# A change to a kernel

A Trainium2 kernel in raw Bass. Each change is traced through the code before it is run; then its result is given, and at the end why.

## The inputs

The reference program's inputs, by name, type and shape:

~~~text
x: float32 [1, 2048, 256]
ctx_1024: float32 [1, 1601, 256]
_lenS2: int32 [1]
L0_xattn_ln_g: float32 [256]
L0_xattn_ln_b: float32 [256]
L0_xattn_Wq: float32 [256, 1024]
L0_xattn_bq: float32 [1024]
L0_xattn_Wk: float32 [256, 1024]
L0_xattn_bk: float32 [1024]
L0_xattn_Wv: float32 [256, 1024]
L0_xattn_bv: float32 [1024]
L0_xattn_Wo: float32 [1024, 256]
L0_xattn_bo: float32 [256]
L0_ffn_gate_w: float32 [8, 256]
L0_ffn_w1: float32 [8, 512, 256]
L0_ffn_w2: float32 [8, 256, 512]
L0_ffn_w3: float32 [8, 512, 256]
~~~

## The kernel

This version passes the check below. Parts that the changes do not touch are left out, as marked.

~~~python
from contextlib import ExitStack
import concourse.bass as bass
from concourse import mybir
P = 128
F32 = mybir.dt.float32
BF16 = mybir.dt.bfloat16
I32 = mybir.dt.int32
U32 = mybir.dt.uint32
ALU = mybir.AluOpType
ACT = mybir.ActivationFunctionType
AX_X = mybir.AxisListType.X
S, D, H, HD = 2048, 256, 16, 64
L = 1601
E, FF = 8, 512
EPS = 1e-5
DT = D // P
KT = -(-L // P)
LP = KT * P
ST = S // P
PAIRS = H // 2
QC = 512
CH = S // QC
QT = QC // P
VW = 2 * HD + 1
# ... lines 25 to 29 left out
WC = 2 * DT * FF + FT * D
MT = (2 * S + E * (P - 1)) // P
KEY_TILES = (10, 11, 12, 13)
class Plan:
    def __init__(self, kt):
# ... lines 35 to 48 left out
        self.block_parts = QT * len(self.parts)
# ... lines 50 to 55 left out
    def parts_of(self, s):
# ... lines 57 to 59 left out
        ahead, at = (2, 0) if m == self.groups - 1 else (1, m + 1)
        return [(i + ahead, n // len(self.parts), n % len(self.parts)) for n in self.parts_at[at]]
# ... lines 62 to 75 left out
def for_key_count(engine, length, program):
    count = engine.value_load(length)
    def choose(plans):
# ... lines 79 to 81 left out
        with engine.If(count <= plans[0] * P):
# ... lines 83 to 86 left out
def need(eng, sem, index, per, count, least=0):
    if isinstance(index, int):
        if per * index + count > 0:
            eng.wait_ge(sem, per * index + count)
    else:
        assert per * least + count > 0
        eng.wait_ge(sem, index * per + count)
def hi_half(ap):
    return ap.bitcast(BF16)
def build(nc, x, ctx_in, length, g, b, w_pairs, b_pairs, bv_pairs, wo, bo, gate, w_exp, rope, keypos, consts, out):
    o_dram = nc.dram_tensor("attention_out", [S, H * HD], F32, kind="Internal").ap()
    x_slots = nc.dram_tensor("expert_inputs", [MT * P, 2 * D], BF16, kind="Internal").ap()
    y_slots = nc.dram_tensor("expert_outputs", [MT * P, D], F32, kind="Internal").ap()
    with ExitStack() as whole:
        def sem(name):
            return whole.enter_context(nc.semaphore(name))
        def maker(stack):
            def sb(name, shape, dt=F32):
                return stack.enter_context(nc.sbuf_tensor(name, shape, dt))
# ... lines 106 to 108 left out
        sb, _ = maker(whole)
        cst = sb("cst", [P, 2 * P + KT + E + E * E + ST + MT])
        zeroed = sem("slots_zeroed")
# ... lines 112 to 115 left out
        with ExitStack() as upto_attend:
# ... lines 117 to 123 left out
            invalid = sb("invalid", [P, LP], BF16)
            validc = sb("validc", [P, KT])
            prepare(nc, sem, maker, locals())
            attend(nc, sem, maker, locals())
        experts(nc, sem, maker, locals())
def prepare(nc, sem, maker, have):
    x, ctx_in, length, g, b, x_slots, zeroed = (have[k] for k in ("x", "ctx_in", "length", "g", "b", "x_slots", "zeroed"))
    rope, keypos, consts, cst = (have[k] for k in ("rope", "keypos", "consts", "cst"))
    XH, XL, CHI, CLO, ropeq, ropek, invalid, validc, ident_b, eps_col, ident = (have[k] for k in (
        "XH", "XL", "CHI", "CLO", "ropeq", "ropek", "invalid", "validc", "ident_b", "eps_col", "ident"))
    NT = KT + ST
    with ExitStack() as ctx:
        sb, pb = maker(ctx)
        zeros = sb("zeros", [P, 2 * D], BF16)
        Z = sb("Z", [P, NT, D])
        keyb = sb("keyb", [P, LP])
        valid = sb("valid", [P, LP])
        len_i = sb("len_i", [P, 1], I32)
# ... lines 142 to 170 left out
        with nc.Block() as block:
            @block.sync
            def _(sp):
                full = (L // P) * P
                sp.dma_start(Z[:, 0:L // P, :], ctx_in[0, 0:full, :].rearrange("(t p) d -> p t d", p=P)).then_inc(ctx_loaded, 16)
                sp.wait_ge(tail_clear, 1)
                sp.dma_start(Z[0:L - full, KT - 1, :], ctx_in[0, full:L, :]).then_inc(ctx_loaded, 16)
                sp.dma_start(Z[:, KT:NT, :], x[0].rearrange("(t p) d -> p t d", p=P)).then_inc(x_loaded, 16)
                sp.dma_start(ropeq[:], rope.rearrange("c p s -> p c s")).then_inc(rope_loaded, 16)
                sp.wait_ge(zeros_made, 1)
                sp.dma_start(x_slots.rearrange("(t p) c -> p t c", p=P),
                             zeros[:].unsqueeze(1).to_broadcast([P, MT, 2 * D])).then_inc(zeroed, 16)
                sp.wait_ge(zeroed, 16)
            @block.scalar
            def _(act):
                act.dma_start(cst[:], consts).then_inc(small_loaded, 16)
                act.dma_start(len_i[:], length.partition_broadcast(P)).then_inc(small_loaded, 16)
                act.dma_start(gb[:, 0, :], g.rearrange("(c p) -> p c", p=P), allow_slow_non_contiguous=True).then_inc(small_loaded, 16)
                act.dma_start(gb[:, 1, :], b.rearrange("(c p) -> p c", p=P), allow_slow_non_contiguous=True).then_inc(small_loaded, 16)
                act.dma_start(keyb[:], keypos.partition_broadcast(P)).then_inc(small_loaded, 16)
                act.wait_ge(consts_made, 1)
                for r, (a, z) in enumerate(((0, NT), (KT, NT))):
# ... lines 193 to 195 left out
                for n, (hi, lo, d, t, k, at) in enumerate(turns):
# ... lines 197 to 204 left out
            def _(dve):
# ... lines 206 to 211 left out
                dve.tensor_scalar(valid[:], keyb[:], len_f[:, 0:1], None, ALU.is_lt).then_inc(valid_made, 1)
                dve.tensor_scalar(invalid[:], keyb[:], len_f[:, 0:1], None, ALU.is_ge)
                dve.tensor_scalar(validc[:], cst[:, P:P + KT], len_f[:, 0:1], None, ALU.is_lt)
                for r, (a, z) in enumerate(((0, NT), (KT, NT))):
# ... lines 216 to 230 left out
                    for t in range(a, z):
                        ins = dve.tensor_scalar(Z[:, t, :], Z[:, t, :], mv[:, r, t, 0:1], rstd[:, r, t:t + 1],
                                                ALU.subtract, ALU.mult)
                    ins.then_inc(normed, 1)
                for n, (hi, lo, d, t, k, at) in enumerate(turns):
                    dve.wait_ge(hi_made, n + 1)
                    dve.tensor_tensor(lo[:, d, t * P:(t + k) * P], T32[:, n % 2, 0:k * P],
                                      hi[:, d, t * P:(t + k) * P], ALU.subtract).then_inc(lo_made, 1)
            @block.gpsimd
            def _(pool):
                pool.memset(zeros[:], 0.0).then_inc(zeros_made, 1)
                pool.wait_ge(valid_made, 1)
                pool.wait_ge(rope_loaded, 16)
                for c in range(2):
                    pool.tensor_tensor(ropek[:, c, :], ropeq[:, c, 0:LP], valid[:], ALU.mult)
            @block.tensor
            def _(pe):
                pe.wait_ge(small_loaded, 80)
                pe.wait_ge(normed, 1)
                for n, (hi, lo, d, t, k, at) in enumerate(turns):
                    if at and turns[n - 1][5] == 0:
# ... lines 252 to 254 left out
                    for j in range(k):
                        ins = pe.transpose(tp[n % NB][:, j, :], Z[:, at + t + j, d * P:(d + 1) * P], ident)
                    ins.then_inc(turned, 1)
def attend(nc, sem, maker, have):
    XH, XL, CHI, CLO, ropeq, ropek, invalid, validc, ident_b = (have[k] for k in (
        "XH", "XL", "CHI", "CLO", "ropeq", "ropek", "invalid", "validc", "ident_b"))
    w_pairs, b_pairs, bv_pairs, o_dram = (have[k] for k in ("w_pairs", "b_pairs", "bv_pairs", "o_dram"))
    length = have["length"].unsqueeze(0)
    with ExitStack() as ctx:
        sb, pb = maker(ctx)
# ... lines 265 to 325 left out
        def body(program, loop_engine):
            with loop_engine.Fori(0, PAIRS - 1) as p:
                program(p, False)
            program(PAIRS - 1, True)
        with nc.Block() as block:
            @block.tensor
            def _(pe):
                def program(pl):
# ... lines 334 to 383 left out
                    def times_v(p, s):
# ... lines 385 to 394 left out
                        for j, (n, t) in enumerate(pl.tiles_of(s)):
                            hi = hi_half(prob[:, s % PRING, j, :])
                            for qt in range(QT):
                                at = (qt % 2) * VW
# ... lines 399 to 406 left out
                    def slot(p, s, last):
# ... lines 408 to 424 left out
                    pe.sem_inc(pv_done, PRING)
# ... lines 426 to 438 left out
            def _(act):
                def program(pl):
                    def load_weights(pair, least=0):
                        need(act, w_lo_made, pair, 1, 0, least)
                        act.dma_start(w32[:], w_pairs[bass.ds(pair, 1)].rearrange("a p k c n -> p (a k) c n")).then_inc(w_loaded, 16)
                        need(act, pj_read_act, pair, QK_UNITS, 0, least)
                        act.dma_start(bqk[:], b_pairs[bass.ds(pair, 1)].rearrange("a p k -> p (a k)")).then_inc(w_loaded, 16)
                        need(act, v_masked, pair, pl.v_units, 0, least)
                        act.dma_start(bvb[:], bv_pairs[bass.ds(pair, 1)].rearrange("a c -> (a c)").partition_broadcast(P)).then_inc(w_loaded, 16)
# ... lines 448 to 495 left out
                    def slot(p, s, last):
# ... lines 497 to 514 left out
                    act.sem_inc(exp_done, 2)
                    act.sem_inc(o_copied, 1)
# ... lines 517 to 526 left out
            def _(dve):
                def program(pl):
                    def cosines(pair, u, least=0):
# ... lines 530 to 532 left out
                        dve.tensor_tensor(by_cos[:, 0:n], q32[:, u % 2, 0:n], (ropeq, ropek)[kind][:, 0, cols], ALU.mult).then_inc(cos_done, 1)
                    def turn(pair, u, least=0):
                        kind, cols, n = pl.unit_block(u)
                        need(dve, cos_done, pair, QK_UNITS, u + 1, least)
                        need(dve, sin_done, pair, QK_UNITS, u + 1, least)
                        need(dve, qk_lo_made, pair, QK_UNITS, u - 1, least)
                        if kind == 0:
                            dve.tensor_tensor(turned[:, u % 2, 0:n], by_cos[:, 0:n], by_sin[:, 0:n], ALU.add).then_inc(turn_done, 1)
                            return
                        dve.tensor_tensor(turned_raw[:, 0:n], by_cos[:, 0:n], by_sin[:, 0:n], ALU.add).then_inc(raw_done, 1)
                        need(dve, raw_done, pair, 4, u - 4 + 1, least)
                        if u == 4:
                            dve.tensor_copy(key0[:], turned_raw[:, 0:1]).then_inc(key0_made, 1)
                            need(dve, key0_made, pair, 1, 1, least)
                        dve.scalar_tensor_tensor(out=turned[:, u % 2, 0:n], in0=invalid[:, cols], scalar=key0[:, 0:1],
                                                 in1=turned_raw[:, 0:n], op0=ALU.mult, op1=ALU.add).then_inc(turn_done, 1)
                    def v_mask(pair, v, least=0):
# ... lines 550 to 553 left out
                        dve.tensor_tensor(v32[:, 0:n, :], pj[:, 0:n * P].rearrange("p (t c) -> p t c", t=n),
                                          bvb[:].unsqueeze(1).to_broadcast([P, n, P]), ALU.add).then_inc(pj_read_dve, 1)
                        need(dve, pj_read_dve, pair, pl.v_units, v + 1, least)
                        dve.tensor_tensor(v32m[:, 0:n, :], v32[:, 0:n, :],
                                          validc[:, ts[0]:ts[-1] + 1].unsqueeze(2).to_broadcast([P, n, P]), ALU.mult).then_inc(v_masked, 1)
                    def v_lo(pair, v, least=0):
                        ts = pl.v_tiles(v)
                        need(dve, v_hi_made, pair, pl.v_units, v + 1, least)
                        for a in range(2):
                            ins = dve.tensor_tensor(next_v[:, a, ts[0]:ts[-1] + 1, 0:HD], v32m[:, 0:len(ts), a * HD:(a + 1) * HD],
# ... lines 564 to 576 left out
                    def max_column(p, b_):
                        need(dve, part_read, p, BLOCKS * pl.block_parts, pl.block_parts * (b_ + 1) + 1)
                        need(dve, row_ready, p, BLOCKS, b_)
                        dve.tensor_reduce(max_col[:], part_max[:, b_ % 2, :, 0:len(pl.parts)], AX_X, ALU.max).then_inc(col_made, 1)
                    def low(p, s):
                        g = pl.gsize[s % pl.groups]
                        need(dve, exp_done, p, BLOCKS * pl.kt, pl.tiles_of(s)[-1][0] + 1 + 2)
                        dve.tensor_tensor(prob_lo[:, s % PRING, 0:g, :], prob[:, s % PRING, 0:g, :],
                                          hi_half(prob[:, s % PRING, 0:g, :])[:, :, 1::2], ALU.subtract).then_inc(lo_dve, 1)
# ... lines 586 to 588 left out
                    def slot(p, s, last):
# ... lines 590 to 608 left out
                    dve.sem_inc(part_read, 1)
# ... lines 610 to 626 left out
            def _(pool):
                def program(pl):
                    def split_weights(pair, least=0):
                        need(pool, w_hi_made, pair, 1, 1, least)
                        pool.tensor_tensor(w_lo[:], w32[:], w_hi[:], ALU.subtract).then_inc(w_lo_made, 1)
                    def sines(pair, u, least=0):
# ... lines 633 to 635 left out
                        pool.tensor_tensor(by_sin[:, 0:n], q32s[:, u % 2, 0:n], (ropeq, ropek)[kind][:, 1, cols], ALU.mult).then_inc(sin_done, 1)
                    def qk_lo(pair, u, least=0):
                        kind, cols, n = pl.unit_block(u)
                        need(pool, qk_hi_made, pair, QK_UNITS, u + 1, least)
                        pool.tensor_tensor(next_lo[kind][:, cols], turned[:, u % 2, 0:n], next_hi[kind][:, cols],
                                          ALU.subtract).then_inc(qk_lo_made, 1)
                    def low(p, s):
                        g = pl.gsize[s % pl.groups]
                        need(pool, exp_done, p, BLOCKS * pl.kt, pl.tiles_of(s)[-1][0] + 1 + 2)
                        pool.tensor_tensor(prob_lo[:, s % PRING, 0:g, :], prob[:, s % PRING, 0:g, :],
                                           hi_half(prob[:, s % PRING, 0:g, :])[:, :, 1::2], ALU.subtract).then_inc(lo_pool, 1)
# ... lines 647 to 651 left out
                    def output(p, i):
                        need(pool, rden_made, p, BLOCKS, i + 1)
                        pool.tensor_tensor(o_sum[:], o_raw[:, i % 2, :, 0:HD], o_raw[:, i % 2, :, HD:2 * HD], ALU.add).then_inc(o_summed, 1)
                        need(pool, o_summed, p, BLOCKS, i + 1)
                        need(pool, o_stored[i % 2], p, 16 * BLOCKS // 2, 16 * (i // 2 + 1))
                        pool.tensor_tensor(o_out[:, i % 2, :, :], o_sum[:], rden[:, i % 2, :].unsqueeze(2).to_broadcast([P, QT, HD]),
                                           ALU.mult).then_inc(o_made, 1)
                    def slot(p, s, last):
# ... lines 660 to 673 left out
                    pool.sem_inc(o_made, 2)
# ... lines 675 to 682 left out
            def _(sp):
                def program(pl):
# ... lines 685 to 697 left out
                    def load_k(pair, a):
                        need(sp, qk_lo_made, pair, QK_UNITS, 8, 0 if isinstance(pair, int) else 1)
# ... lines 700 to 704 left out
                    def load_v(pair, a):
                        need(sp, v_lo_made, pair, pl.v_units, pl.v_units, 0 if isinstance(pair, int) else 1)
                        sp.dma_start(VV[a][:, 0:pl.kt, :], next_v[:, a, 0:pl.kt, :]).then_inc(v_loaded[a], 16)
                    def store(p, i):
# ... lines 709 to 711 left out
                        sp.dma_start(rows[:, :, bass.ds(p * P + a * HD, HD)], o_out[:, i % 2, :, :]).then_inc(o_stored[i % 2], 16)
                    def pair(p, last):
                        for s in range(LAG, BLOCKS * pl.groups + LAG):
                            if s % pl.groups == 1 and s > pl.groups:
                                store(p, s // pl.groups - 1)
                            if last:
# ... lines 718 to 727 left out
                        if not last:
# ... lines 729 to 731 left out
                    for i in range(2):
                        sp.sem_inc(o_stored[i], 16)
# ... lines 734 to 740 left out
                    body(pair, sp)
                    for i in range(2):
                        sp.wait_ge(o_stored[i], 16 + 16 * PAIRS * BLOCKS // 2)
                for_key_count(sp, length, program)
def experts(nc, sem, maker, have):
    x, wo, bo, gate, w_exp, o_dram, out = (have[k] for k in ("x", "wo", "bo", "gate", "w_exp", "o_dram", "out"))
    ident, ident_b, eps_col, rank8, cst, x_slots, y_slots, zeroed = (have[k] for k in (
        "ident", "ident_b", "eps_col", "rank8", "cst", "x_slots", "y_slots", "zeroed"))
    with ExitStack() as both:
        sb, _ = maker(both)
        x1 = sb("x1", [P, ST, D])
        yrows = sb("yrows", [P, ST, 2 * D], BF16)
# ... lines 753 to 757 left out
def project_out(nc, sem, maker, have):
    x, wo, bo, gate, o_dram, ident, eps_col, x1, yrows, logits = (have[k] for k in (
        "x", "wo", "bo", "gate", "o_dram", "ident", "eps_col", "x1", "yrows", "logits"))
    w_exp, we_hi, we_lo = (have[k] for k in ("w_exp", "we_hi", "we_lo"))
    HALF = WC // 2
    J = H * HD // P
    with ExitStack() as ctx:
        sb, pb = maker(ctx)
# ... lines 766 to 768 left out
        wo32 = sb("wo32", [P, J, D])
        wo_hi = sb("wo_hi", [P, J, D], BF16)
        wo_lo = sb("wo_lo", [P, J, D], BF16)
        bob = sb("bob", [P, D])
# ... lines 773 to 777 left out
        normed = sb("normed2", [P, 2, D])
# ... lines 779 to 792 left out
            "yt_ready", "yf_made", "y_hi_made", "y_lo_made", "gp_ready", "gp_read"))
        we_loaded = [sem("we_loaded0"), sem("we_loaded1")]
# ... lines 795 to 801 stand in the diff
                sp.dma_start(wo32[:], wo.rearrange("(j p) d -> p j d", p=P)).then_inc(wo_loaded, 16)
                for t in range(ST):
# ... lines 804 to 807 left out
            def _(act):
                act.dma_start(x1[:], x[0].rearrange("(t p) d -> p t d", p=P)).then_inc(in_loaded, 16)
# ... lines 810 to 816 left out
                for step in range(STEPS):
                    t = step
                    if t < ST:
                        act.wait_ge(ot_ready, t + 1)
# ... lines 821 to 831 stand in the diff
                            act.wait_ge(gp_ready, t - 1)
                        act.activation(YF[:, t % 2, :, :], yt[:, 0:DT, :], ACT.Copy).then_inc(yf_made, 1)
                        act.activation(yrows[:, t, 0:D], normed[:, t % 2, :], ACT.Copy).then_inc(y_hi_made, 1)
                    n = step
# ... lines 836 to 843 left out
            def _(pool):
                pool.wait_ge(wo_hi_made, 1)
                pool.tensor_tensor(wo_lo[:], wo32[:], wo_hi[:], ALU.subtract).then_inc(wo_lo_made, 1)
                pool.wait_ge(in_loaded, 48)
                pool.tensor_tensor(x1[:], x1[:], bob[:].unsqueeze(1).to_broadcast([P, ST, D]), ALU.add).then_inc(bias_added, 1)
                for step in range(STEPS):
                    n = step
# ... lines 851 to 857 stand in the diff
            @block.vector
            def _(dve):
                for step in range(STEPS):
                    t = step
                    if t < ST:
# ... lines 863 to 869 stand in the diff
                        dve.wait_ge(wp_ready, t + 1)
                        dve.tensor_tensor(x1[:, t, :], wp[t % 2][:, 0:D], x1[:, t, :], ALU.add).then_inc(x1_made, 1)
                        dve.wait_ge(x1_made, t + 1)
# ... lines 873 to 879 stand in the diff
                        dve.wait_ge(rs_made, t + 1)
                        if t >= 2:
                            dve.wait_ge(yt_ready, t - 1)
# ... lines 883 to 889 stand in the diff
            @block.tensor
            def _(pe):
                for step in range(STEPS):
                    t = step
# ... lines 894 to 900 left out
                    t = step - 1
                    if 0 <= t < ST:
# ... lines 903 to 906 left out
                            pe.wait_ge(x1_made, t - 1)
                        steps = [(z, w, j) for j in range(J) for z, w in ((OH, wo_hi), (OH, wo_lo), (OL, wo_hi))]
# ... lines 909 to 915 stand in the diff
                            pe.wait_ge(yf_made, t)
# ... lines 917 to 923 stand in the diff
                            pe.wait_ge(gp_read, t)
                        for d in range(DT):
                            ins = pe.matmul(gp[:, 0:E], YF[:, t % 2, d, :], gate_sb[:, d, :], start=d == 0, stop=d == DT - 1)
                        ins.then_inc(gp_ready, 1)
def mixture(nc, sem, maker, have):
    out, x1, yrows, we_hi, we_lo, logits = (have[k] for k in ("out", "x1", "yrows", "we_hi", "we_lo", "logits"))
    cst, rank8, ident_b, x_slots, y_slots, zeroed = (have[k] for k in ("cst", "rank8", "ident_b", "x_slots", "y_slots", "zeroed"))
    at = P + KT + E
    rows_before = cst[:, at:at + P]
    experts_before = cst[:, at + P:at + P + E * E]
    multiples = cst[:, at + P + E * E:at + P + E * E + ST]
    tile_numbers = cst[:, at + P + E * E + ST:at + P + E * E + ST + MT]
# ... lines 936 to 942 stand in the diff
        pick = [sb(f"pick{i}", [P, ST, E]) for i in range(2)]
        top = sb("top", [P, 4, ST])
        ew = sb("ew", [P, 4, ST])
# ... lines 946 to 948 left out
        count = sb("count", [P, E])
        filled = sb("filled", [P, E, ST])
# ... lines 951 to 961 stand in the diff
        hid = sb("hid", [P, 2, FF])
# ... lines 963 to 969 stand in the diff
        pht = [pb(f"pht{i}", [P, 2, FT, P], BF16) for i in range(2)]
        py = [pb(f"py{i}", [P, 512]) for i in range(2)]
        pc = pb("pc", [P, 512])
# ... lines 973 to 978 stand in the diff
        silu_made = sem("silu_made")
        hid_made = sem("hid_made")
        hid_lo_made = sem("hid_lo_made")
        ht_ready = sem("ht_ready")
        ht_hi_made, ht_lo_made = sem("ht_hi_made"), sem("ht_lo_made")
# ... lines 984 to 990 stand in the diff
            with engine.Fori(0, TURNS) as q:
                program(q, range(1, TURN + 1), False)
            program(TURNS, range(1, MT - TURNS * TURN), True)
# ... lines 994 to 1001 stand in the diff
                    sp.dma_start(y_slots[bass.ds((q * TURN + i) * P, P), :], y_out[:, i % 2, :]).then_inc(y_stored[i % 2], 16)
                def turn(q, tiles_, last):
                    for j in tiles_:
                        if not last or j + 2 < tiles_.stop:
                            load(j + 2, q)
# ... lines 1007 to 1020 stand in the diff
            @block.scalar
            def _(act):
                def silu(i, q=0):
                    need(act, up1_ready, q, TURN, i + 1)
                    need(act, hid_made, q, TURN, i)
                    act.activation(act_s[:, i % 2, :], p1[:], ACT.Silu).then_inc(silu_made, 1)
                def results(i, q=0):
                    need(act, ht_ready, q, TURN, i + 1)
                    need(act, down_ready, q, TURN, i + 1)
                    act.activation(hT[:, i % 2, 0, :, :], pht[0][:, 0, :, :], ACT.Copy).then_inc(ht_hi_made, 1)
                    need(act, down_ready, q, TURN, i + 1 + 2)
                    need(act, y_stored[i % 2], q, 8 * TURN, 16 * (i // 2) + 16)
                    act.activation(y_out[:, i % 2, :], py[i % 2][:, 0:D], ACT.Copy).then_inc(y_made, 1)
                def turn(q, tiles_, last):
                    for j in tiles_:
                        silu(j, q)
                        results(j - 1, q)
                act.sem_inc(y_made, 2)
                act.sem_inc(ht_hi_made, 1)
                act.wait_ge(routed, 1)
                act.activation(ew[:, 0, :], top[:, 2, :], ACT.Exp).then_inc(exp_made, 1)
                silu(0)
                body(turn, act)
# ... lines 1044 to 1074 stand in the diff
                def then(ins):
                    chain[0] += 1
                    ins.then_inc(picked, 1)
                    dve.wait_ge(picked, chain[0])
                def choose():
                    ranks = rank8.unsqueeze(1).to_broadcast([P, ST, E])
                    left = logits
                    for k in range(2):
                        def wide(row):
                            return top[:, row, :].unsqueeze(2).to_broadcast([P, ST, E])
                        then(dve.tensor_reduce(top[:, k, :], left[:], AX_X, ALU.max))
                        then(dve.tensor_tensor(g8[0][:], left[:], wide(k), ALU.is_ge))
                        then(dve.tensor_tensor(g8[1][:], g8[0][:], ranks, ALU.mult))
                        then(dve.tensor_reduce(top[:, 3, :], g8[1][:], AX_X, ALU.max))
                        then(dve.tensor_tensor(pick[k][:], g8[1][:], wide(3), ALU.is_equal))
                        if k == 0:
                            then(dve.scalar_tensor_tensor(out=g8[2][:], in0=pick[0][:], scalar=-3e38, in1=logits[:],
                                                          op0=ALU.mult, op1=ALU.add))
                            left = g8[2]
                    dve.tensor_tensor(chosen[:], pick[0][:], pick[1][:], ALU.add).then_inc(chosen_made, 1)
                    dve.tensor_tensor(top[:, 2, :], top[:, 1, :], top[:, 0, :], ALU.subtract).then_inc(routed, 1)
                def place():
                    dve.wait_ge(counted, 1)
                    then(dve.tensor_copy(count[:], py[0][:, 0:E]))
                    then(dve.tensor_tensor(filled[:], count[:].unsqueeze(2).to_broadcast([P, E, ST]),
                                           multiples.unsqueeze(1).to_broadcast([P, E, ST]), ALU.is_gt))
                    then(dve.tensor_reduce(tiles[:, 0, :], filled[:], AX_X, ALU.add))
                    then(dve.tensor_tensor(tri[:], tiles[:, 0, :].unsqueeze(1).to_broadcast([P, E, E]),
                                           experts_before.rearrange("p (a b) -> p a b", b=E), ALU.mult))
                    then(dve.tensor_reduce(tiles[:, 1, :], tri[:], AX_X, ALU.add))
                    then(dve.tensor_scalar(tiles[:, 3, :], tiles[:, 1, :], float(P), None, ALU.mult))
                    then(dve.tensor_tensor(slot_of[:], pc[:, 0:ST * E].rearrange("p (t e) -> p t e", e=E),
                                           tiles[:, 3, :].unsqueeze(1).to_broadcast([P, ST, E]), ALU.add))
# ... lines 1108 to 1125 stand in the diff
                def hidden(i, q=0):
# ... lines 1127 to 1132 stand in the diff
                    dve.tensor_copy(hT[:, i % 2, 1, :, :], pht[1][:, 0, :, :]).then_inc(ht_lo_made, 1)
                def turn(q, tiles_, last):
                    for j in tiles_:
                        turn_low(j - 1, q)
# ... lines 1137 to 1142 stand in the diff
                dve.memset(ones_b[:], 1.0)
                choose()
                place()
                weights()
# ... lines 1147 to 1163 stand in the diff
                    need(pe, x_tile[i % 2], q, 8 * TURN, 16 * (i // 2 + 1))
                    need(pe, xt_made, q, TURN, i)
                    for h in range(2):
                        for d in range(DT):
                            ins = pe.transpose(pxt[:, h, d, :], x_in[:, i % 2, (h * DT + d) * P:(h * DT + d + 1) * P], ident_b[:])
                    ins.then_inc(xt_ready, 1)
                def up(expert, which, i, q=0):
                    need(pe, xt_made, q, TURN, i + 1)
                    if which == 0:
                        need(pe, silu_made, q, TURN, i)
                    else:
                        need(pe, hid_made, q, TURN, i + 1)
                    steps = [(h, w, d) for d in range(DT) for h, w in ((0, we_hi), (0, we_lo), (1, we_hi))]
                    for n, (h, w, d) in enumerate(steps):
                        at = which * W3 + d * FF
                        ins = pe.matmul((p1, p3)[which][:], xT[:, i % 2, h, d, :],
                                        w[:, bass.ds(expert, 1), at:at + FF].rearrange("p a c -> p (a c)"),
                                        start=n == 0, stop=n == len(steps) - 1)
                    ins.then_inc((up1_ready, up3_ready)[which], 1)
                def turn_hidden(i, q=0):
                    need(pe, hid_lo_made, q, TURN, i + 1)
                    need(pe, ht_hi_made, q, TURN, i + 1)
                    need(pe, ht_lo_made, q, TURN, i + 1)
                    for f in range(FT):
                        pe.transpose(pht[0][:, 0, f, :], hi_half(hid[:, i % 2, :])[:, 2 * f * P + 1:2 * (f + 1) * P:2], ident_b[:])
                    for f in range(FT):
                        ins = pe.transpose(pht[1][:, 0, f, :], hid_lo[:, i % 2, f * P:(f + 1) * P], ident_b[:])
                    ins.then_inc(ht_ready, 1)
                def down(expert, i, q=0):
                    need(pe, ht_hi_made, q, TURN, i + 1 + 1)
                    need(pe, ht_lo_made, q, TURN, i + 1 + 1)
                    need(pe, y_made, q, TURN, i + 1)
                    for f in range(FT):
                        for n, (h, w) in enumerate(((0, we_hi), (0, we_lo), (1, we_hi))):
                            at = W2 + f * D
                            ins = pe.matmul(py[i % 2][:, 0:D], hT[:, i % 2, h, f, :],
                                            w[:, bass.ds(expert, 1), at:at + D].rearrange("p a c -> p (a c)"),
                                            start=f == 0 and n == 0, stop=f == FT - 1 and n == 2)
                    ins.then_inc(down_ready, 1)
                def turn(q, tiles_, last):
                    def owner_of(j):
                        return pe.value_load(owner[0:1, bass.ds(q * TURN + j, 1)], min_val=0, max_val=E - 1)
                    before, mine = owner_of(0), owner_of(1)
                    for j in tiles_:
                        up(mine, 0, j, q)
                        turn_hidden(j - 1, q)
                        up(mine, 1, j, q)
                        if not last or j + 1 < tiles_.stop:
                            turn_x(j + 1, q)
                        down(before, j - 1, q)
                        if j + 1 < tiles_.stop:
                            before, mine = mine, owner_of(j + 1)
                pe.sem_inc(down_ready, 2)
                pe.wait_ge(chosen_made, 1)
                pe.matmul(pc[:, 0:ST * E], before_b[:], chosen[:].rearrange("p t e -> p (t e)"), start=True, stop=False)
                for t in range(ST - 1):
                    pe.matmul(pc[:, (t + 1) * E:ST * E], ones_b[:], chosen[:, t:t + 1, :].to_broadcast([P, ST - 1 - t, E]),
# ... lines 1221 to 1224 left out
                pe.wait_ge(owner_made, 1)
                first = pe.value_load(owner[0:1, 0:1], min_val=0, max_val=E - 1)
# ... lines 1227 to 1230 left out
                body(turn, pe)
                turn_hidden(MT - 1)
                down(pe.value_load(owner[0:1, MT - 1:MT], min_val=0, max_val=E - 1), MT - 1)
# ... lines 1234 to 1276 left out
~~~

## The check

Each version is built for the chip and then run in the instruction-level simulator with its race detector on. The run must end, and the outputs must be finite and agree with the reference within bounds. A version can fail by a data race, a semaphore race, a deadlock, NaN or inf, wrong values, a read of memory that it has not written, or a refusal by the build. The simulator fills memory that was never written with NaN and refuses most reads of bytes that still belong to an earlier tile. The race detector takes semaphore waits and drains, with what follows from them, as order. Queue order serves between TensorE's matmuls and transposes, except in the row-tile case below; on another engine it does not order a compute instruction's write after an earlier compute instruction's read, whatever the distance. It also counts as data races, when nothing orders them, two engines on one PSUM bank and 32-partition quadrant, reads included; two matmuls from different row tiles of one tiling mode into one bank and quadrant; and two Pool instructions in which different Q7 cores both read or both write the same 16 partitions, the cores being counted from each operand's start partition. A wait on an engine's compute instruction covers its earlier compute instructions. Most reads of SBUF or PSUM bytes last written under another tensor's name are refused, padding included.

## Change 1, to the kernel above

~~~diff
--- before.py
+++ after.py
@@ -795,7 +795,7 @@
         we_hi_made, we_lo_made = sem("we_hi_made"), sem("we_lo_made")
         def half(w, n):
             return w[:, n // 2, (n % 2) * HALF:(n % 2 + 1) * HALF]
-        STEPS = ST + 4
+        STEPS = ST + 5
         with nc.Block() as block:
             @block.sync
             def _(sp):
@@ -821,11 +821,11 @@
                         if t >= 2:
                             act.wait_ge(wp_ready, t - 1)
                         act.activation(OH[:, t % 2, :, :], ot[t % 2][:].rearrange("p b k c -> p (b k) c"), ACT.Copy).then_inc(oh_made, 1)
-                    t = step - 1
+                    t = step - 2
                     if 0 <= t < ST:
                         act.wait_ge(mv_made, t + 1)
                         act.activation(std[:, t % 2:t % 2 + 1], mv[:, t % 2, 1:2], ACT.Sqrt, bias=eps_col[:]).then_inc(sd_made, 1)
-                    t = step - 3
+                    t = step - 4
                     if 0 <= t < ST:
                         act.wait_ge(yt_ready, t + 1)
                         if t >= 2:
@@ -851,7 +851,7 @@
                     if n < 2 * E:
                         pool.wait_ge(we_hi_made, n + 1)
                         pool.tensor_tensor(half(we_lo, n), we32[:, n % 2, :], half(we_hi, n), ALU.subtract).then_inc(we_lo_made, 1)
-                    t = step - 3
+                    t = step - 4
                     if 0 <= t < ST:
                         pool.wait_ge(y_hi_made, t + 1)
                         pool.tensor_tensor(yrows[:, t, D:2 * D], normed[:, t % 2, :], yrows[:, t, 0:D], ALU.subtract).then_inc(y_lo_made, 1)
@@ -863,7 +863,7 @@
                         dve.wait_ge(oh_made, t + 1)
                         dve.tensor_tensor(OL[:, t % 2, :, :], ot[t % 2][:].rearrange("p b k c -> p (b k) c"), OH[:, t % 2, :, :],
                                           ALU.subtract).then_inc(ol_made, 1)
-                    t = step - 1
+                    t = step - 2
                     if 0 <= t < ST:
                         if t == 0:
                             dve.wait_ge(bias_added, 1)
@@ -873,7 +873,7 @@
                         dve.bn_stats(stats[:, t % 2, :], x1[:, t, :]).then_inc(st_made, 1)
                         dve.wait_ge(st_made, t + 1)
                         dve.bn_aggr(mv[:, t % 2, :], stats[:, t % 2, :]).then_inc(mv_made, 1)
-                    t = step - 2
+                    t = step - 3
                     if 0 <= t < ST:
                         dve.wait_ge(sd_made, t + 1)
                         dve.reciprocal(rstd[:, t % 2:t % 2 + 1], std[:, t % 2:t % 2 + 1]).then_inc(rs_made, 1)
@@ -883,7 +883,7 @@
                             dve.wait_ge(y_lo_made, t - 1)
                         dve.tensor_scalar(normed[:, t % 2, :], x1[:, t, :], mv[:, t % 2, 0:1], rstd[:, t % 2:t % 2 + 1],
                                           ALU.subtract, ALU.mult).then_inc(nm_made, 1)
-                    t = step - 4
+                    t = step - 5
                     if 0 <= t < ST:
                         dve.wait_ge(gp_ready, t + 1)
                         dve.tensor_copy(logits[:, t, :], gp[:, 0:E]).then_inc(gp_read, 1)
@@ -909,7 +909,7 @@
                         for n, (z, w, j) in enumerate(steps):
                             ins = pe.matmul(wp[t % 2][:, 0:D], z[:, t % 2, j, :], w[:, j, :], start=n == 0, stop=n == len(steps) - 1)
                         ins.then_inc(wp_ready, 1)
-                    t = step - 3
+                    t = step - 4
                     if 0 <= t < ST:
                         pe.wait_ge(nm_made, t + 1)
                         if t >= 1:
@@ -917,7 +917,7 @@
                         for d in range(DT):
                             ins = pe.transpose(yt[:, d, :], normed[:, t % 2, d * P:(d + 1) * P], ident)
                         ins.then_inc(yt_ready, 1)
-                    t = step - 4
+                    t = step - 5
                     if 0 <= t < ST:
                         pe.wait_ge(yf_made, t + 1)
                         if t >= 1:
@@ -936,7 +936,6 @@
     W3, W2 = DT * FF, 2 * DT * FF
     TURN = 6
     TURNS = (MT - 2) // TURN
-    GT = 2
     with ExitStack() as ctx:
         sb, pb = maker(ctx)
         g8 = [sb(f"g8_{i}", [P, ST, E]) for i in range(3)]
@@ -951,11 +950,19 @@
         tiles = sb("tiles", [P, 4, E])
         tri = sb("tri", [P, E, E])
         slot_of = sb("slot_of", [P, ST, E])
-        slot_f = sb("slot_f", [P, 2, ST])
+        slot_f = sb("slot_f", [P, 4, ST])
         slot = sb("slot", [P, 2, ST], U32)
+        first_low = sb("first_low", [P, 2, ST])
+        ew_part = sb("ew_part", [P, 4, ST])
+        ew_by = sb("ew_by", [P, 2, ST])
         ended = sb("ended", [1, MT, E])
         owner_f = sb("owner_f", [1, 2, MT])
         owner = sb("owner", [1, MT], I32)
+        scatter_f = sb("scatter_f", [1, 2, MT])
+        scatters = sb("scatters", [1, MT], I32)
+        below_f = sb("below_f", [1, 2, MT])
+        stores_f = sb("stores_f", [1, 2, 4])
+        stores = sb("stores", [1, 4], I32)
         x_in = sb("x_in", [P, 2, 2 * D], BF16)
         xT = sb("xT", [P, 2, 2, DT, P], BF16)
         act_s = sb("act_s", [P, 2, FF])
@@ -963,7 +970,8 @@
         hid_lo = sb("hid_lo", [P, 2, FF], BF16)
         hT = sb("hT", [P, 2, 2, FT, P], BF16)
         y_out = sb("y_out", [P, 2, D])
-        picked_y = sb("picked_y", [P, 2, 2 * GT, D])
+        y_low = yrows[:].rearrange("p t c -> p (t c)").bitcast(F32).rearrange("p (t d) -> p t d", d=D)
+        y_high = sb("y_high", [P, ST, D])
         p1 = pb("p1", [P, FF])
         p3 = pb("p3", [P, FF])
         pxt = pb("pxt", [P, 2, DT, P], BF16)
@@ -973,6 +981,7 @@
         routed, picked, exp_made, chosen_made, counted, slots_made, owner_made = (sem(n) for n in (
             "routed", "picked", "exp_made", "chosen_made", "counted", "slots_made", "owner_made"))
         scattered = sem("scattered")
+        load_turn = sem("load_turn")
         x_tile = [sem("x_tile0"), sem("x_tile1")]
         xt_ready, xt_made = sem("xt_ready"), sem("xt_made")
         up1_ready, up3_ready = sem("up1_ready"), sem("up3_ready")
@@ -984,7 +993,9 @@
         down_ready = sem("down_ready")
         y_made = sem("y_made")
         y_stored = [sem("y_stored0"), sem("y_stored1")]
-        gathered = [sem(f"gathered{i}") for i in range(2)]
+        low_gathered = sem("low_gathered")
+        high_gathered = [sem(f"high_gathered{c}") for c in range(CH)]
+        stores_seen = sem("stores_seen")
         weighted = sem("weighted")
         stored = sem("stored")
         def body(program, engine):
@@ -994,8 +1005,11 @@
         with nc.Block() as block:
             @block.sync
             def _(sp):
-                def load(i, q=0, least=0):
-                    need(sp, xt_ready, q, TURN, i - 1, least)
+                def load(i, q=0):
+                    if not isinstance(q, int) or i >= 2:
+                        need(sp, xt_ready, q, TURN, i - 1)
+                    sp.sem_inc(load_turn, 1)
+                    sp.wait_ge(scattered, sp.value_load(scatters[0:1, bass.ds(q * TURN + i, 1)], min_val=1, max_val=32 * ST))
                     sp.dma_start(x_in[:, i % 2, :], x_slots[bass.ds((q * TURN + i) * P, P), :]).then_inc(x_tile[i % 2], 16)
                 def store(i, q=0):
                     need(sp, y_made, q, TURN, i + 1 + 2)
@@ -1007,14 +1021,14 @@
                         store(j - 1, q)
                 for i in range(2):
                     sp.sem_inc(y_stored[i], 16)
-                sp.wait_ge(scattered, 16 * 2 * ST)
+                sp.wait_ge(owner_made, 1)
                 load(0)
                 load(1)
                 load(2)
                 body(turn, sp)
                 store(MT - 1)
                 for c in range(CH):
-                    sp.wait_ge(weighted, 2 * QT * (c + 1))
+                    sp.wait_ge(weighted, ST + QT * (c + 1))
                     sp.dma_start(out[0, c * QC:(c + 1) * QC, :].rearrange("(t p) d -> p t d", p=P),
                                  x1[:, c * QT:(c + 1) * QT, :]).then_inc(stored, 16)
                 sp.wait_ge(stored, 16 * CH)
@@ -1044,31 +1058,29 @@
                 results(MT - 1)
             @block.gpsimd
             def _(pool):
-                def low(i, q=0):
-                    need(pool, hid_made, q, TURN, i + 1 + 1)
-                    pool.tensor_tensor(hid_lo[:, i % 2, :], hid[:, i % 2, :], hi_half(hid[:, i % 2, :])[:, 1::2],
-                                       ALU.subtract).then_inc(hid_lo_made, 1)
-                def turn(q, tiles_, last):
-                    for j in tiles_:
-                        low(j, q)
+                def gather(into, k, t, done):
+                    pool.indirect_dma_start(into[:, t, :], None, y_slots,
+                                            bass.IndirectOffsetOnAxis(slot[:, k, t:t + 1], 0)).then_inc(done, 16)
+                def wait_stores(k):
+                    for i in range(2):
+                        at = 2 * k + i
+                        count = pool.value_load(stores[0:1, at:at + 1], min_val=16, max_val=16 * MT)
+                        pool.wait_ge(y_stored[i], count)
+                        pool.sem_inc(stores_seen, 1)
                 pool.wait_ge(zeroed, 16)
                 pool.wait_ge(slots_made, 1)
-                for t in range(ST):
-                    for k in range(2):
+                for k in range(2):
+                    for t in range(ST):
                         pool.indirect_dma_start(x_slots, bass.IndirectOffsetOnAxis(slot[:, k, t:t + 1], 0),
                                                 yrows[:, t, :], None).then_inc(scattered, 16)
-                low(0)
-                body(turn, pool)
-                for i in range(2):
-                    pool.wait_ge(y_stored[i], 16 + 16 * ((MT + 1 - i) // 2))
-                for n in range(ST // GT):
-                    if n >= 2:
-                        pool.wait_ge(weighted, 2 * GT * (n - 1))
-                    for t in range(GT):
-                        for k in range(2):
-                            pool.indirect_dma_start(picked_y[:, n % 2, 2 * t + k, :], None, y_slots,
-                                                    bass.IndirectOffsetOnAxis(slot[:, k, n * GT + t:n * GT + t + 1], 0)
-                                                    ).then_inc(gathered[n % 2], 16)
+                pool.wait_ge(owner_made, 1)
+                pool.wait_ge(scattered, 16 * 2 * ST)
+                wait_stores(0)
+                for t in range(ST):
+                    gather(y_low, 0, t, low_gathered)
+                wait_stores(1)
+                for t in range(ST):
+                    gather(y_high, 1, t, high_gathered[t // QT])
             @block.vector
             def _(dve):
                 chain = [0]
@@ -1108,18 +1120,37 @@
                     for k in range(2):
                         then(dve.tensor_tensor(g8[k][:], slot_of[:], pick[k][:], ALU.mult))
                         then(dve.tensor_reduce(slot_f[:, k, :], g8[k][:], AX_X, ALU.add))
-                    dve.tensor_copy(slot[:], slot_f[:]).then_inc(slots_made, 1)
+                    then(dve.tensor_tensor(slot_f[:, 2, :], slot_f[:, 0, :], slot_f[:, 1, :], ALU.min))
+                    then(dve.tensor_tensor(slot_f[:, 3, :], slot_f[:, 0, :], slot_f[:, 1, :], ALU.max))
+                    dve.tensor_copy(slot[:], slot_f[:, 2:4, :]).then_inc(slots_made, 1)
                     then(dve.tensor_tensor(tiles[:, 2, :], tiles[:, 1, :], tiles[:, 0, :], ALU.add))
                     then(dve.tensor_tensor(ended[:], tile_numbers[0:1, :].unsqueeze(2).to_broadcast([1, MT, E]),
                                            tiles[0:1, 2, :].unsqueeze(1).to_broadcast([1, MT, E]), ALU.is_ge))
                     then(dve.tensor_reduce(owner_f[:, 0, :], ended[:], AX_X, ALU.add))
                     then(dve.tensor_scalar(owner_f[:, 1, :], owner_f[:, 0, :], float(E - 1), None, ALU.min))
-                    dve.tensor_copy(owner[:], owner_f[:, 1, :]).then_inc(owner_made, 1)
+                    then(dve.tensor_copy(owner[:], owner_f[:, 1, :]))
+                    then(dve.tensor_scalar(scatter_f[:, 0, :], tile_numbers[0:1, :], tiles[0:1, 2, 0:1], None, ALU.is_ge))
+                    then(dve.tensor_scalar(scatter_f[:, 1, :], scatter_f[:, 0, :], 16.0 * ST, 16.0 * ST, ALU.mult, ALU.add))
+                    then(dve.tensor_copy(scatters[:], scatter_f[:, 1, :]))
+                    for k in range(2):
+                        then(dve.tensor_scalar(below_f[:, k, :], tile_numbers[0:1, :], tiles[0:1, 2, E - 2 + k:E - 1 + k], None,
+                                               ALU.is_lt))
+                        for i in range(2):
+                            at = 2 * k + i
+                            then(dve.tensor_reduce(stores_f[:, 0, at:at + 1], below_f[:, k, i::2], AX_X, ALU.add))
+                    then(dve.tensor_scalar(stores_f[:, 1, :], stores_f[:, 0, :], 16.0, 16.0, ALU.mult, ALU.add))
+                    dve.tensor_copy(stores[:], stores_f[:, 1, :]).then_inc(owner_made, 1)
                 def weights():
                     dve.wait_ge(exp_made, 1)
                     then(dve.tensor_scalar(ew[:, 1, :], ew[:, 0, :], 1.0, None, ALU.add))
                     then(dve.reciprocal(ew[:, 2, :], ew[:, 1, :]))
                     then(dve.tensor_tensor(ew[:, 3, :], ew[:, 0, :], ew[:, 2, :], ALU.mult))
+                    then(dve.tensor_tensor(first_low[:, 0, :], slot_f[:, 0, :], slot_f[:, 1, :], ALU.is_lt))
+                    then(dve.tensor_tensor(first_low[:, 1, :], slot_f[:, 0, :], slot_f[:, 1, :], ALU.is_gt))
+                    for k in range(2):
+                        for m in range(2):
+                            then(dve.tensor_tensor(ew_part[:, 2 * k + m, :], ew[:, 2 + m, :], first_low[:, (k + m) % 2, :], ALU.mult))
+                        then(dve.tensor_tensor(ew_by[:, k, :], ew_part[:, 2 * k, :], ew_part[:, 2 * k + 1, :], ALU.add))
                 def turn_x(i, q=0):
                     need(dve, xt_ready, q, TURN, i + 1)
                     dve.tensor_copy(xT[:, i % 2, :, :, :], pxt[:]).then_inc(xt_made, 1)
@@ -1127,6 +1158,10 @@
                     need(dve, silu_made, q, TURN, i + 1)
                     need(dve, up3_ready, q, TURN, i + 1)
                     dve.tensor_tensor(hid[:, i % 2, :], act_s[:, i % 2, :], p3[:], ALU.mult).then_inc(hid_made, 1)
+                def low(i, q=0):
+                    need(dve, hid_made, q, TURN, i + 1 + 1)
+                    dve.tensor_tensor(hid_lo[:, i % 2, :], hid[:, i % 2, :], hi_half(hid[:, i % 2, :])[:, 1::2],
+                                      ALU.subtract).then_inc(hid_lo_made, 1)
                 def turn_low(i, q=0):
                     need(dve, ht_ready, q, TURN, i + 1)
                     need(dve, down_ready, q, TURN, i + 1)
@@ -1137,6 +1172,7 @@
                         hidden(j, q)
                         if not last or j + 1 < tiles_.stop:
                             turn_x(j + 1, q)
+                        low(j, q)
                 dve.sem_inc(hid_made, 1)
                 dve.sem_inc(ht_lo_made, 1)
                 dve.tensor_copy(before_b[:], rows_before)
@@ -1147,17 +1183,18 @@
                 turn_x(0)
                 hidden(0)
                 turn_x(1)
+                low(0)
                 body(turn, dve)
                 turn_low(MT - 1)
-                for t in range(ST):
-                    n = t // GT
-                    dve.wait_ge(gathered[n % 2], 16 * 2 * GT * (n // 2 + 1))
-                    for k in range(2):
+                dve.wait_ge(low_gathered, 16 * ST)
+                for k, y in enumerate((y_low, y_high)):
+                    for t in range(ST):
                         if k == 1:
-                            dve.wait_ge(weighted, 2 * t + 1)
-                        dve.scalar_tensor_tensor(out=x1[:, t, :], in0=picked_y[:, n % 2, 2 * (t % GT) + k, :],
-                                                 scalar=ew[:, 2 + k, t:t + 1], in1=x1[:, t, :],
-                                                 op0=ALU.mult, op1=ALU.add).then_inc(weighted, 1)
+                            dve.wait_ge(weighted, t + 1)
+                            if t % QT == 0:
+                                dve.wait_ge(high_gathered[t // QT], 16 * QT)
+                        dve.scalar_tensor_tensor(out=x1[:, t, :], in0=y[:, t, :], scalar=ew_by[:, k, t:t + 1],
+                                                 in1=x1[:, t, :], op0=ALU.mult, op1=ALU.add).then_inc(weighted, 1)
             @block.tensor
             def _(pe):
                 def turn_x(i, q=0):
~~~

### Trace

1. Hunks in order.
 - project_out: `STEPS` ST+4 to ST+5. Stages std, mv and x1 move from step-1 to step-2, normed from step-2 to step-3, yt/YF/yrows from step-3 to step-4, gp/logits from step-4 to step-5. Buffers OH, wp, mv, std, rstd, normed, yt, gp keep their sizes.
 - mixture tensors: `GT` and `picked_y` go. `slot_f` grows to 4 rows. New: `first_low`, `ew_part`, `ew_by`, `scatter_f`, `scatters`, `below_f`, `stores_f`, `stores`, `y_high`, and `y_low` as a view of `yrows`.
 - Semaphores: `load_turn`, `low_gathered`, `high_gathered[c]`, `stores_seen` are new; `gathered` goes.
 - SP: the wait for 512 on `scattered` becomes a per-tile wait on a loaded value; output waits become `ST + QT * (c + 1)`.
 - Pool: `low` leaves; scatters run k outer, t inner; gathers run in two passes behind `wait_stores`.
 - DVE: slots sorted into low and high; new counts; weights per low/high; `low` arrives; the final sums run k outer.

2. Does the later LN stage deadlock project_out? At step s=10, DVE x1 takes t=8 and waits `wp_ready` 9. PE makes wp 8 at its step 9. ACT std t=8 waits `mv_made` 9 from DVE step 10, whose earlier wait is `oh_made` 11, which ACT issues before std. DVE normed t=7 waits `sd_made` 8 from ACT step 9. PE yt t=6 waits `nm_made` 7 from DVE step 9. ACT YF t=6 waits `yt_ready` 7. DVE logits t=5 waits `gp_ready` 6, and PE gp t=5 waits `yf_made` 6 from ACT step 9. PE wp t=9 waits `x1_made` 8, t=7, from DVE step 9. No cycle. The first trips are guarded by `0 <= t`; the last, logits t=15, is at step 20 and STEPS is 21.

3. Are two-deep buffers still safe? wp(t) waits `x1_made` t-1, which covers the read of wp(t-2). OH(t) waits `wp_ready` t-1. normed(t) waits `yt_ready` and `y_lo_made` t-1, the yrows activation lying before the Pool subtraction by `y_hi_made`. std(t) waits `mv_made` t+1; DVE issued reciprocal(t-2) one step before that bn_aggr. The mv-to-normed distance is unchanged at one step. The explicit waits close this; left-out lines carry the rest of the ot waits.

4. Does `low` on DVE deadlock? PE in turn j does up 0, `turn_hidden(j - 1)`, up 1, `turn_x(j+1)`, down. DVE in turn j does `turn_low(j-1)`, `hidden(j)`, `turn_x(j+1)`, `low(j)`. `turn_hidden(j-1)` needs `hid_lo_made` j, which is `low(j-1)` of the previous trip, or the prologue's `low(0)` for j=1. For the last tile, j=38, `low(38)` precedes PE's `turn_hidden(MT - 1)`. hid[j%2] is rewritten only after up3(j), which PE issues after waiting `hid_lo_made` j, so `low(j-2)` has ended. hid_lo[j%2] was read for j-2, and `turn_low(j-1)` waits `ht_ready` j. Closed.

5. Are the counts right? MT = (4096+1016)//128 = 39. `tiles[:, 2, :]` is the cumulative end tile of each expert. Slots rise with expert number, so a token's slot in expert 0 is always its min. Tile n below expert 0's end gives 256, all others 512. The low slots end with expert E-2, and `tiles[0:1, 2, E - 2 + k:...]` takes that end for k=0 and the total end for k=1. The even and odd views have 20 and 19 columns; `16n+16` matches the initial `sem_inc(y_stored[i], 16)`. Each `then` is waited on before the next read. Closed as arithmetic.

6. Are weights matched? ew_by[0] = ew2·(s0<s1) + ew3·(s0>s1), and ew_by[1] the reverse. The slots of one token differ, so each weight meets its row. Closed.

7. `y_low` overlays yrows under the same tensor: 16·512·2 B = 16 KiB = 16·256·4 B. Scatters read yrows; Pool waits `scattered` 512 before the first gather writes there. DVE reads after `low_gathered` 256, which is all 16 gathers. Each `high_gathered[c]` has exactly 4 gathers and waits 64. Closed.

8. Can different stores meet the Pool waits on `y_stored[i]`? Store i+2 is issued after `y_made`, and ACT waited `y_stored[i % 2]` before making that result. One DMA per semaphore is therefore in flight, and every prefix value names one set of stores. Closed for the count.

9. Can different increments meet SP's wait on `scattered`? The increments are `.then_inc(scattered, 16)` on 32 Pool DMAs: k=0, t=0..15 first, then k=1, t=0..15. No wait stands between the two passes; Pool next waits on `scattered` only at 512. For tile 0 with expert 0 holding tiles, SP waits `scattered` for 256, with all 32 DMAs possibly in flight. The value 256 may then come from, say, 15 DMAs of k=0 and one of k=1.

10. Does the shared Pool queue order these completions? The Trainium skill's DMA page states that two DMAs through one engine and queue are not ordered in their writes, that SWDGE posts +1 from each of 16 engines that finish independently, and that two DMAs in flight on one semaphore let a wait pass early. The removed wait for 512 was immune, since it was the total. For these Pool DMAs the check also takes only semaphore waits and drains, with what follows from them, as order. So 256 does not prove that the low rows have landed, and the wait can be met by different increments. This does not close.

11. Does `sp.wait_ge(owner_made, 1)` help? It is a DVE increment after `slots_made`; it orders nothing about Pool's DMAs. `load_turn` is only incremented in the printed lines. Neither closes step 9. Expert 0 normally holds tiles among 4096 choices over 8 experts, so the first `load(0)` takes the 256 value.

12. DRAM overlap: SP reads x_slots tiles of expert 0 while k=1 scatters write other rows, and gathers read low rows of y_slots while SP stores expert 7's tiles. By actual rows these are disjoint. Whether an indirect DMA is judged by its rows or by the whole tensor is not shown. Under step 9 the k=0 scatter is also not surely before the load of the same rows, so the memory conflict shares the cause.

13. SBUF growth is about 8 KiB for `y_high` over `picked_y` plus small rows; the total cannot be formed from the printed lines.

14. Ranking: the mid-stream wait at 256 on `scattered` is met at the first load and has 32 unordered increments behind it. A data-race report on x_slots, from the same missing order or whole-tensor treatment, comes second. The pipeline shift and the new arithmetic hold. The forecast is a semaphore race on `scattered`.

Verdict before the run: it fails with a semaphore race (chance of passing: 14 in 100).

### Result

The version failed with a semaphore race.

~~~text
SemaphoreRace: SP (I-24313) waits for semaphore $196 scattered >= 256, which can be met by Pool (I-24684) (incremented it to 16), Pool (I-24687) (incremented it to 32), Pool (I-24690) (incremented it to 48), Pool (I-24693) (incremented it to 64), Pool (I-24696) (incremented it to 80), Pool (I-24699) (incremented it to 96), Pool (I-24702) (incremented it to 112), Pool (I-24705) (incremented it to 128), Pool (I-24708) (incremented it to 144), Pool (I-24711) (incremented it to 160), Pool (I-24714) (incremented it to 176), Pool (I-24717) (incremented it to 192), Pool (I-24720) (incremented it to 208), Pool (I-24723) (incremented it to 224), Pool (I-24726) (incremented it to 240), Pool (I-24729) (incremented it to 256) and also by Pool (I-24726) (incremented it to 240), Pool (I-24729) (incremented it to 256), Pool (I-24732) (incremented it to 272), Pool (I-24735) (incremented it to 288), Pool
~~~

## Trying a fix

Steps 9 and 10 found it: SP's wait for `scattered` >= 256 counts Pool I-24684 to I-24729, yet I-24732 and later can supply it; the message is cut there. The `k == 1` scatters must follow all sixteen counted completions, so Pool needs a wait between the passes.

~~~diff
--- before.py
+++ after.py
@@ -1071,4 +1071,6 @@
                 pool.wait_ge(slots_made, 1)
                 for k in range(2):
+                    if k == 1:
+                        pool.wait_ge(scattered, 16 * ST)
                     for t in range(ST):
                         pool.indirect_dma_start(x_slots, bass.IndirectOffsetOnAxis(slot[:, k, t:t + 1], 0),
~~~

At most sixteen increments can exist before Pool passes 256, so every later one is ordered after those that SP counts. The 512 waits stay totals; no space or new count is added, and Pool's wait depends only on issued DMAs. The remaining risk is a hidden data race, if indirect access to `x_slots` or `y_slots` is judged by whole tensor: expert 0 loads overlap the second pass, and low gathers overlap stores. A pass is the likelier outcome. Chance of passing: 71 in 100.

The patched version passed the check.

The run confirms that Pool's wait at 256 removes the semaphore race and uncovers no second fault; the patched version was not run on a chip. It cures the fault with more order than needed: the `k == 1` scatters no longer start while `k == 0` scatters are in flight. Expert 0's loads may still overlap the second pass. One semaphore per pass, with SP waiting for the second one's total only for tiles past expert 0, would keep both overlaps.

## Why change 1 failed

A wait for part of a semaphore's total names a set of DMAs only if every uncounted increment is ordered after the wait or after the increments that it counted. Before the change, `sp.wait_ge(scattered, 16 * 2 * ST)` asked for the whole total, so no uncounted increment existed. The loaded value 256 took that protection away.

A chip could be harmed (not run). The Trainium skill's DMA page says that DMAs through one queue are not ordered in their writes, and that a shared semaphore can pass early while an earlier DMA has not landed. Then `x_in` could load rows not yet scattered.

The trace in hindsight. The decision fell in steps 9 and 10, which hold. Step 12's doubt about whole-tensor treatment is settled for `x_slots` as far as the run goes: the patched version passes although low tiles may be loaded while high scatters are in flight. Step 14's possible second fault, a race on `x_slots`, did not appear there, since the low rows are awaited first and the high scatters write other rows. Step 13 left the space total open, and the build accepted it. Steps 3 and 13 leaned on left-out lines.

To carry over. When a wait for the full total of a DMA semaphore is lowered to a part of it, check whether later DMAs on the same semaphore can be in flight before the counted ones have landed; if they can, give each part its own semaphore and wait for its full total, or hold the later DMAs behind a wait for the earlier part.
